# A change to a kernel

A Trainium2 kernel in raw Bass. Each change is traced through the code before it is run; then its result is given, and at the end why.

## The inputs

From the reference program:

~~~python
kernel_name = 'mk_gnn_preln_d2_gnn_r8_5d20ee'
~~~

The reference program's inputs, by name, type and shape:

~~~text
x: float32 [6250, 48]
src: int32 [200000]
dst: int32 [200000]
edge_attr_40: float32 [200000, 40]
edge_weight: float32 [200000]
node_type_119: int32 [6250]
node_vec: float32 [6250]
L0_gnn_Wq: float32 [4, 48, 48]
L0_gnn_gq: float32 [4, 48]
L0_gnn_bq: float32 [4, 48]
L0_gnn_Wk: float32 [4, 48, 48]
L0_gnn_gk: float32 [4, 48]
L0_gnn_bk: float32 [4, 48]
L0_gnn_Wm: float32 [4, 48, 48]
L0_gnn_Wu: float32 [4, 96, 48]
L0_gnn_go: float32 [4, 48]
L0_gnn_bo: float32 [4, 48]
L0_gnn_F1W: float32 [40, 48]
L0_gnn_F1b: float32 [48]
L0_gnn_F2W: float32 [48, 48]
L0_gnn_F2b: float32 [48]
L0_gnn_gn: float32 [48]
L0_gnn_bn: float32 [48]
L0_gnn_emb: float32 [119, 32]
L0_gnn_adapt: float32 [32, 32]
~~~

## The kernel

This version passes the check below. Parts that the changes do not touch are left out, as marked.

~~~python
from contextlib import ExitStack
import concourse.bass as bass
from concourse import mybir
F32, BF16, FP8, I32 = mybir.dt.float32, mybir.dt.bfloat16, mybir.dt.float8e4, mybir.dt.int32
ALU, ACT, AX = mybir.AluOpType, mybir.ActivationFunctionType, mybir.AxisListType
ds = bass.ds
N, E, H, RBF, L, G, NELEM = 6250, 200000, 48, 40, 4, 32, 119
CUT, KSTEP, ALPHA = 6.0, 5, 0.8
P = 128
NB = -(-N // P)
TAIL = N - (NB - 1) * P
NPAD = NB * P
CAP = P
EP = 125
ET = E // EP
NS = 8
SC = ET // NS
JB = 10
CELLS = NB * NB
GRID = CELLS * P
NOV = E // P
F_SRC, F_DST, F_W, F_BS, F_BD, RW = 40, 41, 42, 43, 44, 45
GC = 7
NG = NB // GC
KW = H + 1
DW = 2 * H + 1
GW = H + 1 + G
BIG = 1e30
HALF_PI = 1.5707963267948966
ENGINES = ("sync", "tensor", "vector", "scalar", "gpsimd")
def build(nc, x, src, dst, edge_attr_40, edge_weight, node_type_119, node_vec, Wq, gq, bq, Wk, gk, bk, Wm, Wu, go,
          bo, F1W, F1b, F2W, F2b, gn, bn, emb, adapt, out, debug=None):
    REC = nc.dram_tensor("edge_records", (GRID + NOV * P, RW), F32)
    OHD = nc.dram_tensor("one_hots", (NB, NG, P, 3 * GC * P // 4), F32)
    ADJ = nc.dram_tensor("adjacency", (NB, P, NB * P), BF16)
# ... lines 36 to 39 left out
    with ctx:
        def sem(name):
            return ctx.enter_context(nc.semaphore(name))
# ... lines 43 to 51 left out
            def __init__(self, name, each, owner):
                self.sem, self.each, self.owner = sem(name), each, owner
# ... lines 54 to 92 left out
        attr_flipped = Rows("gate_attributes_flipped", NG, "tensor")
        src_flipped = Rows("gate_src_flipped", NG, "tensor")
        dst_flipped = Rows("gate_dst_flipped", NG, "tensor")
        hidden = Rows("gate_hidden", NG, "tensor")
        adj_made = Rows("gate_adjacency_made", NG, "tensor")
        looked_up = Rows("gate_looked_up", NG, "tensor")
        scattered = Rows("gate_scattered", NG, "tensor")
        src_taken = Rows("gate_src_taken", NG, "scalar")
        dst_taken = Rows("gate_dst_taken", NG, "scalar")
        src_copied = Rows("gate_src_copied", NG, "scalar")
        activated = Rows("gate_activated", NG, "scalar")
        adj_taken = Rows("gate_adjacency_taken", NG, "scalar")
        first_part = Rows("gate_first_part", NG, "scalar")
        second_part = Rows("gate_second_part", NG, "scalar")
        recs_loaded = Rows("gate_records_loaded", 16, "sync")
        hots_stored = [Rows(f"gate_hots_stored_{g}", 32, "sync") for g in range(NG)]
        all_rows += [hot_src, attr_taken, mlp_taken, nodes_taken, valued, pair_made, pair_added, cut_link, row_added, angled, waved, hot_dst,
                     table_staged, first_rest, third_part, attr_flipped, src_flipped, dst_flipped, hidden, adj_made,
                     looked_up, scattered, src_taken, dst_taken, src_copied, activated, adj_taken, first_part, second_part,
                     recs_loaded, *hots_stored]
        s_cells = [[sem(f"cells_loaded_{p}_{g}") for g in range(NG)] for p in range(2)]
        def scope():
            return ExitStack()
        def sb(stack, name, shape, dt=F32):
            return stack.enter_context(nc.sbuf_tensor(name, shape, dt))
        X = sb(ctx, "X", [P, NB, H])
        HN = sb(ctx, "HN", [P, NB, H])
        ACC = sb(ctx, "ACC", [P, NB, KW])
        SMAX = sb(ctx, "SMAX", [P, NB])
        DEG = sb(ctx, "DEG", [P, NB])
        MULT = sb(ctx, "MULT", [P, NB])
        LOGM = sb(ctx, "LOGM", [P, NB])
        STAT = sb(ctx, "STAT", [P, 4, NB])
# ... lines 126 to 135 left out
        LP = sb(ctx, "LP", [P, 6, L, H])
        GN = sb(ctx, "GN", [P, 2, H])
        WQK = sb(ctx, "WQK", [H, L, 2 * H])
        WM = sb(ctx, "WM", [H, L, H])
        WU = sb(ctx, "WU", [H, L, 2, H])
# ... lines 141 to 145 left out
        psum = ctx.enter_context(nc.psum_tensor("psum", [P, 8 * 512], F32))
        def bank(b, n=1):
            return psum[:, b * 512:(b + n) * 512]
# ... lines 149 to 174 left out
        with scope() as st:
            z_row = sb(st, "z_row", [NELEM, NPAD], I32)
            z_hot = sb(st, "z_hot", [NELEM, NPAD])
            EMB = sb(st, "EMB", [NELEM, 2 * G])
            embT = sb(st, "embT", [G, NELEM])
            adapt_sb = sb(st, "adapt_sb", [G, G])
        with scope() as st:
            TD = sb(st, "TD", [P, 3, NB, DW], BF16)
            TS = sb(st, "TS", [P, 3, NB, KW], BF16)
            with scope() as s2:
                HT = sb(s2, "HT", [H, NPAD])
                AT = sb(s2, "AT", [H, NPAD])
                W1 = sb(s2, "W1", [P, NB, DW])
                W2 = sb(s2, "W2", [P, NB, DW])
            with scope() as s2:
# ... lines 190 to 207 left out
                ES = sb(s2, "ES", [P, 2, 1])
# ... lines 209 to 242 left out
        with scope() as st:
            AJ = sb(st, "AJ", [P, 2, NB, 4 * P], BF16)
# ... lines 245 to 253 left out
        def program(name, e):
            count = [0]
            def serial(steps, wait_last=False):
                for who, fn, inc in steps:
                    if who == name:
                        e.wait_ge(order, count[0])
                        fn(e).then_inc(order, inc)
                    count[0] += inc
            def barrier():
                for who in ENGINES:
                    if who == name:
                        e.wait_ge(order, count[0])
                        e.drain().then_inc(order, 1)
                    count[0] += 1
                e.wait_ge(order, count[0])
# ... lines 269 to 280 left out
            def of_row(what, c, back=0, plain=True):
                e.wait_ge(what.sem, e.snap(row, min_val=2, max_val=1 << 20) * what.each + (c - back * what.each))
                if plain:
                    e.sem_inc(absorb, 1)
            def in_turn(steps):
                off = 0
                for who, fn, inc in steps:
                    if who == name:
                        e.wait_ge(turn, e.snap(turns, min_val=1, max_val=1 << 29) + off)
                        e.sem_inc(absorb, 1)
                        fn(e).then_inc(turn, inc)
                    off += inc
                e.reg_add(turns, turns, off)
            def in_turn_end():
                e.wait_ge(turn, e.snap(turns, min_val=1, max_val=1 << 29))
                e.sem_inc(absorb, 1)
            def sy(fn): return ("sync", fn, 16)
            def po(fn): return ("gpsimd", fn, 1)
            def v(fn): return ("vector", fn, 1)
            def a(fn): return ("scalar", fn, 1)
            def t(fn): return ("tensor", fn, 1)
            def many(fns):
                def run(e):
                    for f in fns:
                        last = f(e)
                    return last
                return run
            def bc(ap, shape):
                return ap.broadcast_to(shape)
# ... lines 310 to 321 left out
                def mult_main(e):
                    with nc.allow_non_contiguous_dma(reason="one column of node values per block"):
                        return e.dma_start(MULT[:, 0:NB - 1], node_vec[0:(NB - 1) * P].rearrange("(b p) -> p b", p=P))
# ... lines 325 to 351 left out
            def count_cells():
# ... lines 353 to 374 left out
                HG = NS
# ... lines 376 to 420 left out
            def extra_count():
                e.wait_ge(order, count[0])
                e.sem_inc(absorb, 1)
                return e.value_load(n_extra[0:1, 0:1], min_val=0, max_val=NOV)
            def fill_extra():
                barrier()
                n = extra_count()
                with e.If(n > 0):
                    with e.Fori(0, n) as j:
                        in_turn([sy(lambda e: e.dma_start(rec_extra[ds(j, 1), :, :].rearrange("o p w -> (o p) w"), zeros[:, 0:RW]))])
                    in_turn_end()
                barrier()
            def place_edges():
                ITER = SC
# ... lines 435 to 439 left out
                def scattered(i):
                    e.wait_ge(s_scat[i % 10], 16 * NS * (i // 10 + 1))
# ... lines 442 to 503 left out
                        def link(ins):
                            c[0] += 1
                            ins.then_inc(s_load, 1)
                            e.wait_ge(s_load, 6 * i + c[0])
# ... lines 508 to 527 left out
            def wide(ap, w=H):
                return ap.unsqueeze(2).broadcast_to([P, NB, w])
            def every(ap, w=H):
                return ap.unsqueeze(1).broadcast_to([P, NB, w])
            def normalise(to, of, tmp, g=None, b=None):
# ... lines 533 to 547 left out
                return steps
            def split(parts, of, rest):
                return [
                    a(lambda e: e.copy(parts[0], of)),
                    v(lambda e: e.tensor_tensor(rest, of, parts[0], ALU.subtract)),
                    a(lambda e: e.copy(parts[1], rest)),
                    v(lambda e: e.tensor_tensor(parts[2], rest, parts[1], ALU.subtract)),
                ]
            def transposed(to, of):
                steps = []
                for b0 in range(0, NB, 16):
                    n = min(16, NB - b0)
                    steps += [
                        t(many([lambda e, b0=b0, k=k: e.transpose(bank(0, 4)[0:H, k * P:(k + 1) * P], of[:, b0 + k, 0:H], ident[:, :])
                                for k in range(n)])),
                        a(lambda e, b0=b0, n=n: e.copy(to[:, b0 * P:(b0 + n) * P], bank(0, 4)[0:H, 0:n * P])),
                    ]
                return steps
# ... lines 566 to 606 left out
            def after_gate():
                tot = STAT[:, 2, :]
                serial([
                    v(lambda e: e.tensor_scalar(tot, ACC[:, :, H], 1e-8, None, ALU.max)),
                    v(lambda e: e.reciprocal(STAT[:, 3, :], tot)),
                    v(lambda e: e.tensor_tensor(W1[:, :, 0:H], ACC[:, :, 0:H], wide(STAT[:, 3, :]), ALU.mult)),
                    v(lambda e: e.tensor_tensor(W1[:, :, 0:H], W1[:, :, 0:H], HN[:, :, :], ALU.add)),
                    *normalise(HN[:, :, :], W1[:, :, 0:H], W2[:, :, 0:H], GN[:, 0, :], GN[:, 1, :]),
                ])
# ... lines 616 to 658 left out
            def one(ap):
                return ap
            def bd_of(bd, k, n=1):
                return slice(bd + k, bd + k + n) if isinstance(bd, int) else ds(bd, n)
            def build_one_hots(n, ohg):
                spots = bank(0, 2)
                where = lambda f: rec[:, 0:n, f:f + 1].broadcast_to([P, n, P])
                iotas = iota_f[:, :].unsqueeze(1).broadcast_to([P, n, P])
                flip = lambda of: t(many([lambda e, c=c: e.matmul(spots[:, c * P:(c + 1) * P], of[:, c, :], ident8[:, :], start=True, stop=True) for c in range(n)]))
                take = lambda k: a(lambda e: e.activation(ohg[:, k, 0:n, :], spots[:, 0:n * P].rearrange("p (c e) -> p c e", c=n), ACT.Copy, saturate=False))
                return [
                    v(lambda e: e.tensor_tensor(ohg[:, 2, 0:n, :], iotas, where(F_SRC), ALU.is_equal, saturate=False)),
                    v(lambda e: e.tensor_tensor(oh_d[:, 0:n, :], iotas, where(F_DST), ALU.is_equal, saturate=False)),
                    flip(ohg[:, 2, :, :]), take(0), flip(oh_d[:, :, :]), take(1),
                ]
            def gather(n, spot, hot, rows, width):
                return t(many([lambda e, c=c, k=k: e.matmul(spot(c), hot[:, c, :], rows(c, k)[:, 0:width], start=k == 0, stop=k == 2)
                               for c in range(n) for k in range(3)]))
            def stage_src(bs, w=KW):
                return v(lambda e: e.tensor_copy(ts_row[:, :, 0:w], TS[:, :, ds(bs, 1), 0:w].rearrange("p k o w -> p k (o w)")))
            def stage_dst(bd, w=DW):
                return v(lambda e: e.tensor_copy(td_row[:, :, 0:w], TD[:, :, ds(bd, 1), 0:w].rearrange("p k o w -> p k (o w)")))
            def dst_rows(bd):
                return (lambda c, k: TD[:, k, bd + c, :]) if isinstance(bd, int) else (lambda c, k: td_row[:, k, :])
            src_rows = lambda c, k: ts_row[:, k, :]
            def scatter(n, hots, vals, spot):
                return t(many([lambda e, c=c: e.matmul(spot, hots[:, c, :], vals[:, c, :], start=c == 0, stop=c == n - 1) for c in range(n)]))
            d_spot = lambda c: bank(2, 2)[:, c * P:c * P + DW]
            d_all = lambda n: bank(2, 2)[:, 0:GC * P].rearrange("p (c w) -> p c w", w=P)[:, 0:n, :]
            q_spot = lambda c: bank(4)[:, c * KW:(c + 1) * KW]
            q_all = lambda n, w=KW: bank(4)[:, 0:n * KW].rearrange("p (c w) -> p c w", w=KW)[:, :, 0:w]
            def gate_values(n, ohg, bs, bd):
                both = range(0, n * P, 512)
                return [
                    t(many([lambda e, c=c: e.transpose(bank(0, 2)[0:RBF, c * P:(c + 1) * P], rec[:, c, 0:RBF], ident[:, :]) for c in range(n)])),
                    v(lambda e: e.tensor_copy(attrT[:, 0:n * P], bank(0, 2)[0:RBF, 0:n * P])),
                    t(many([lambda e, k=k: e.matmul(bank(0, 2)[0:H, k:min(k + 512, n * P)], F1[:, :], attrT[:, k:min(k + 512, n * P)], start=True, stop=True)
                            for k in both])),
                    a(lambda e: e.activation(act1[:, 0:n * P], bank(0, 2)[0:H, 0:n * P], ACT.Silu, bias=F1B[:, 0:1])),
                    t(many([f for c in range(n) for f in (
                        lambda e, c=c: e.matmul(bank(5)[:, c * H:(c + 1) * H], act1[:, c * P:(c + 1) * P], F2[0:H, :], start=True, stop=False),
                        lambda e, c=c: e.matmul(bank(5)[:, c * H:(c + 1) * H], ones_row[:, :], F2B[:, :], start=False, stop=True))])),
                    gather(n, lambda c: d_spot(c)[:, 0:GW], ohg[:, 1], dst_rows(bd), GW),
                    gather(n, lambda c: q_spot(c)[:, 0:G], ohg[:, 0], src_rows, G),
                    a(lambda e: e.copy(src_e[:, 0:n, :], q_all(n, G))),
                    v(lambda e: e.tensor_tensor(src_e[:, 0:n, :], src_e[:, 0:n, :], d_all(n)[:, :, KW:GW], ALU.mult)),
                    v(lambda e: e.tensor_reduce(cw[:, 2, 0:n], src_e[:, 0:n, :], AX.X, ALU.add)),
                    v(lambda e: e.tensor_tensor(gate[:, 0:n, :], bank(5)[:, 0:n * H].rearrange("p (c h) -> p c h", h=H),
                                                cw[:, 2, 0:n].unsqueeze(2).broadcast_to([P, n, H]), ALU.add)),
                    v(lambda e: e.tensor_tensor(gate[:, 0:n, :], gate[:, 0:n, :], d_all(n)[:, :, 0:H], ALU.mult)),
                    v(lambda e: e.scalar_tensor_tensor(cw[:, 0, 0:n], rec[:, 0:n, F_W], -1.0, rec[:, 0:n, F_W], ALU.mult, ALU.max)),
                    v(lambda e: e.tensor_scalar(cw[:, 0, 0:n], cw[:, 0, 0:n], CUT, None, ALU.min)),
                    a(lambda e: e.activation(cw[:, 1, 0:n], cw[:, 0, 0:n], ACT.Sin, bias=half_pi[:, 0:1], scale=-2 * HALF_PI / CUT)),
                    v(lambda e: e.tensor_scalar(cw[:, 1, 0:n], cw[:, 1, 0:n], 0.5, 0.5, ALU.mult, ALU.add)),
                    v(lambda e: e.scalar_tensor_tensor(cw[:, 0, 0:n], rec[:, 0:n, F_W], CUT, cw[:, 1, 0:n], ALU.is_lt, ALU.mult)),
                    v(lambda e: e.tensor_tensor(val[:, 0:n, 0:H], gate[:, 0:n, :], cw[:, 0, 0:n].unsqueeze(2).broadcast_to([P, n, H]), ALU.mult)),
                    v(lambda e: e.tensor_copy(val[:, 0:n, H:KW], d_all(n)[:, :, H:KW])),
                    a(lambda e: e.copy(os32[:, 0:n, :], ohg[:, 2, 0:n, :])),
                    scatter(n, os32, val, bank(6)[:, 0:KW]),
                    v(lambda e: e.tensor_tensor(ACC[:, ds(bs, 1), :], ACC[:, ds(bs, 1), :], bank(6)[:, 0:KW].unsqueeze(1), ALU.add)),
                ]
            def degrees(n, bd):
                return [
                    t(many([lambda e, c=c: e.matmul(bank(7)[:, c:c + 1], oh_d[:, c, :], ones8[:, :], start=True, stop=True) for c in range(n)])),
                    v(lambda e: e.tensor_tensor(DEG[:, bd_of(bd, 0, n)], DEG[:, bd_of(bd, 0, n)], bank(7)[:, 0:n], ALU.add)),
                ]
            def adjacency(ohg, bs, g):
                return [
                    t(many([lambda e, c=c: e.matmul(bank(0, 2)[:, c * P:(c + 1) * P], ohg[:, 2, c, :], oh_d[:, c, :], start=True, stop=True) for c in range(GC)])),
                    a(lambda e: e.copy(adj_out[:, :, :], bank(0, 2)[:, 0:GC * P].rearrange("p (c e) -> p c e", c=GC))),
                    sy(lambda e: e.dma_start(ADJ[ds(bs, 1), :, g * GC * P:(g + 1) * GC * P].rearrange("o p w -> (o p) w"),
                                             adj_out[:, :, :].rearrange("p c e -> p (c e)"))),
                    sy(lambda e: e.dma_start(OHD[ds(bs, 1), g, :, :].rearrange("o p w -> (o p) w"), ohg.rearrange("p k c e -> p (k c e)").bitcast(F32))),
                ]
            def load_rec(bs, g):
                return sy(lambda e: e.dma_start(rec[:, :, :].rearrange("p c w -> p (c w)"),
                                                rec_rows[ds(bs, 1), :, g * GC * RW:(g + 1) * GC * RW].rearrange("o p w -> (o p) w")))
            def extra_chunks(body):
                barrier()
                n = extra_count()
                with e.If(n > 0):
                    with e.Fori(0, n) as j:
                        in_turn([sy(lambda e: e.dma_start(rec[:, 0, :], rec_extra[ds(j, 1), :, :].rearrange("o p w -> (o p) w")))])
                        in_turn_end()
                        bs = e.value_load(rec[0:1, 0, F_BS:F_BS + 1].bitcast(I32), min_val=0, max_val=NB - 1)
                        bd = e.value_load(rec[0:1, 0, F_BD:F_BD + 1].bitcast(I32), min_val=0, max_val=NB - 1)
                        in_turn([(who, lambda e: e.drain(), 1) for who in ENGINES])
                        in_turn(body(bs, bd))
                    in_turn_end()
                barrier()
            def gate_row(b, p, now=True, then=True):
                sl = lambda r: slice(r, r + 1) if isinstance(r, int) else ds(r, 1)
                of = lambda k: k % NG
                buf = lambda k: (p + k) % 2
                par = lambda k: p if k >= 0 else 1 - p
                cols = lambda k: slice(of(k) * GC, (of(k) + 1) * GC)
                wide_a, wide_b, wide_c = bank(0, 2), bank(2, 2), bank(4, 2)
                looked = wide_c[:, 0:GC * P].rearrange("p (c w) -> p c w", w=P)
                mlp = bank(6)[:, 0:GC * H].rearrange("p (c h) -> p c h", h=H)
                counts = bank(6)[:, GC * H:GC * H + NB]
                total = bank(7)[:, 0:3 * KW]
                w_of = lambda r: recs_g[:, r, :, F_W]
                halves = [(c, min(c + 512, GC * P)) for c in range(0, GC * P, 512)]
                def until(what, k, plain=True):
                    of_row(what, of(k) + 1, back=-(k // NG), plain=plain)
                def until_row(what, k, c=1, plain=True):
                    of_row(what, c, back=-(k // NG), plain=plain)
                def stages(plan):
                    for g in range(NG):
                        for lag, fn in plan:
                            if now if g - lag >= 0 else then:
                                fn(g - lag)
                if name == "sync":
                    if now:
                        of_row(recs_loaded, 16, back=1)
                        of_row(hidden, NG, back=2)
                        e.dma_start(recs_g[:, p, :, :].rearrange("p c w -> p (c w)"),
                                    rec_rows[sl(b), :, :].rearrange("o p w -> (o p) w")).then_inc(recs_loaded.sem, 16)
                    if then:
                        for g in range(NG):
                            of_row(dst_taken, g + 1, back=1)
                            e.dma_start(OHD[sl(b - 1), g, :, :].rearrange("o p w -> (o p) w"),
                                        hots[:, g].rearrange("p k c e -> p (k c e)").bitcast(F32)).then_inc(hots_stored[g].sem, 16)
                            of_row(adj_taken, g + 1, back=1)
                            e.dma_start(ADJ[sl(b - 1), :, g * GC * P:(g + 1) * GC * P].rearrange("o p w -> (o p) w"),
                                        adjs[:, g].rearrange("p c e -> p (c e)")).then_inc(hots_stored[g].sem, 16)
                if name == "tensor":
                    def flip_attr(k):
                        until_row(recs_loaded, k, 16)
                        until(activated, k - 1)
                        for c in range(GC):
                            last = e.transpose(wide_a[0:RBF, c * P:(c + 1) * P], recs_g[:, par(k), of(k) * GC + c, 0:RBF], ident[:, :])
                        last.then_inc(attr_flipped.sem, 1)
                    def flip_src(k):
                        until(hot_src, k)
                        until(adj_taken, k - 1)
                        for c in range(GC):
                            last = e.matmul(wide_b[:, c * P:(c + 1) * P], hots[:, of(k), 2, c, :], ident8[:, :], start=True, stop=True)
                        last.then_inc(src_flipped.sem, 1)
                    def flip_dst(k):
                        until(hot_dst, k)
                        until(nodes_taken, k - 2)
                        for c in range(GC):
                            last = e.matmul(wide_c[:, c * P:(c + 1) * P], hots_dst[:, of(k), c, :], ident8[:, :], start=True, stop=True)
                        last.then_inc(dst_flipped.sem, 1)
                    def hide(k):
                        until(attr_taken, k)
                        for c, d in halves:
                            last = e.matmul(wide_a[0:H, c:d], F1[:, :], attr_t[:, buf(k), c:d], start=True, stop=True)
                        last.then_inc(hidden.sem, 1)
                    def make_adj(k):
                        until(src_taken, k)
                        for c in range(GC):
                            last = e.matmul(wide_b[:, c * P:(c + 1) * P], hots[:, of(k), 2, c, :], hots_dst[:, of(k), c, :], start=True, stop=True)
                        last.then_inc(adj_made.sem, 1)
                    def look_up(k):
                        until(activated, k)
                        until(mlp_taken, k - 1)
                        for c in range(GC):
                            e.matmul(counts[:, of(k) * GC + c:of(k) * GC + c + 1], hots_dst[:, of(k), c, :], ones8[:, :], start=True, stop=True)
                        for c in range(GC):
                            e.matmul(mlp[:, c, :], act_t[:, buf(k), c * P:(c + 1) * P], F2[:, :], start=True, stop=True)
                        until_row(table_staged, k)
                        if now or k + 1 < 0:
                            until(dst_taken, k + 1)
                        else:
                            until(nodes_taken, k - 1)
                        for c in range(GC):
                            for j in range(3):
                                e.matmul(looked[:, c, 0:GW], hots[:, of(k), 1, c, :], TD[:, j, of(k) * GC + c, 0:GW], start=j == 0, stop=j == 2)
                            for j in range(3):
                                last = e.matmul(looked[:, c, GW:GW + G], hots[:, of(k), 0, c, :], table_g[:, par(k), j, :], start=j == 0, stop=j == 2)
                        last.then_inc(looked_up.sem, 1)
                    def scatter_group(k):
                        if of(k) == 0:
                            until_row(row_added, k - NG)
                        until(third_part, k)
                        for c in range(GC):
                            last = e.matmul(total, hots[:, of(k), 2, c, :], vals3_g[:, of(k), c, :, :].rearrange("p k w -> p (k w)"),
                                            start=of(k) + c == 0, stop=of(k) * GC + c == NB - 1)
                        last.then_inc(scattered.sem, 1)
                    stages([(1, flip_attr), (1, flip_src), (1, flip_dst), (1, hide), (1, make_adj), (2, look_up), (5, scatter_group)])
                if name == "vector":
                    def link(c, ins):
                        ins.then_inc(cut_link.sem, 1)
                        of_row(cut_link, c, plain=False)
                    def make_hot(k):
                        until_row(recs_loaded, k, 16)
                        until(scattered, k - NG)
                        of_row(hots_stored[of(k)], 32, back=1 - k // NG)
                        e.tensor_tensor(hots[:, of(k), 2, :, :], iota_f[:, :].unsqueeze(1).broadcast_to([P, GC, P]),
                                        recs_g[:, par(k), cols(k), F_SRC:F_SRC + 1].broadcast_to([P, GC, P]), ALU.is_equal, saturate=False).then_inc(hot_src.sem, 1)
                        e.tensor_tensor(hots_dst[:, of(k), :, :], iota_f[:, :].unsqueeze(1).broadcast_to([P, GC, P]),
                                        recs_g[:, par(k), cols(k), F_DST:F_DST + 1].broadcast_to([P, GC, P]), ALU.is_equal, saturate=False).then_inc(hot_dst.sem, 1)
                    def take_attr(k):
                        until(attr_flipped, k)
                        until(hidden, k - 2)
                        e.tensor_copy(attr_t[:, buf(k), :], wide_a[0:RBF, 0:GC * P]).then_inc(attr_taken.sem, 1)
                    def angles(k):
                        if of(k) == 0:
                            until_row(waved, k - NG)
                            link(1, e.scalar_tensor_tensor(angle[:, :], w_of(p), -1.0, w_of(p), ALU.mult, ALU.max))
                            e.tensor_scalar(angle[:, :], angle[:, :], CUT, None, ALU.min).then_inc(angled.sem, 1)
                    def cut(k):
                        if of(k) == 0:
                            until_row(waved, k)
                            link(2, e.tensor_scalar(wave[:, :], wave[:, :], 0.5, 0.5, ALU.mult, ALU.add))
                            link(3, e.scalar_tensor_tensor(cutoff[:, p, :], w_of(p), CUT, wave[:, :], ALU.is_lt, ALU.mult))
                    def make_values(k):
                        until(src_copied, k)
                        e.tensor_tensor(pairs[:, :, :], looked[:, :, KW:GW], src_g[:, :, :], ALU.mult).then_inc(pair_made.sem, 1)
                        until(pair_made, k, plain=False)
                        e.tensor_reduce(pair_sum[:, :], pairs[:, :, :], AX.X, ALU.add).then_inc(pair_added.sem, 1)
                        until(pair_added, k, plain=False)
                        if of(k) == NG - 1:
                            e.tensor_tensor(DEG[:, :], DEG[:, :], counts, ALU.add)
                        e.tensor_tensor(gates[:, 0, :, :], mlp, pair_sum[:, :].unsqueeze(2).broadcast_to([P, GC, H]), ALU.add).then_inc(mlp_taken.sem, 1)
                        until(mlp_taken, k, plain=False)
                        until(third_part, k - NG)
                        e.tensor_copy(vals_g[:, of(k), :, H:KW], looked[:, :, H:KW])
                        e.tensor_tensor(gates[:, 1, :, :], gates[:, 0, :, :], looked[:, :, 0:H], ALU.mult).then_inc(nodes_taken.sem, 1)
                        until(nodes_taken, k, plain=False)
                        e.tensor_tensor(vals_g[:, of(k), :, 0:H], gates[:, 1, :, :], cutoff[:, par(k), cols(k)].unsqueeze(2).broadcast_to([P, GC, H]), ALU.mult).then_inc(valued.sem, 1)
                    def add_row(k):
                        if of(k) == NG - 1:
                            until(scattered, k)
                            e.tensor_reduce(sum_g[:, :], total.rearrange("p (k w) -> p w k", k=3), AX.X, ALU.add).then_inc(row_added.sem, 1)
                            of_row(row_added, 1, back=1)
                            e.tensor_tensor(ACC[:, sl(b - 1), :], ACC[:, sl(b - 1), :], sum_g[:, :].unsqueeze(1), ALU.add)
                    stages([(6, add_row), (0, make_hot), (0, angles), (1, take_attr), (1, cut), (2, make_values)])
                if name == "scalar":
                    def wave_of(k):
                        if of(k) == 0:
                            until_row(angled, k)
                            e.activation(wave[:, :], angle[:, :], ACT.Sin, bias=half_pi[:, 0:1], scale=-2 * HALF_PI / CUT).then_inc(waved.sem, 1)
                    def take_hot(j, flipped, taken, at):
                        def take(k):
                            until(flipped, k)
                            of_row(hots_stored[of(k)], 32, back=1 - k // NG)
                            e.activation(hots[:, of(k), j, :, :], at[:, 0:GC * P].rearrange("p (c e) -> p c e", c=GC), ACT.Copy, saturate=False).then_inc(taken.sem, 1)
                        return take
                    def activate(k):
                        until(hidden, k)
                        until(looked_up, k - 2)
                        e.activation(act_t[0:H, buf(k), :], wide_a[0:H, 0:GC * P], ACT.Silu, bias=F1B[:, 0:1]).then_inc(activated.sem, 1)
                    def copy_src(k):
                        until(looked_up, k)
                        until(pair_made, k - 1)
                        e.copy(src_g[:, :, :], looked[:, :, GW:GW + G]).then_inc(src_copied.sem, 1)
                    def take_adj(k):
                        until(adj_made, k)
                        e.copy(adjs[:, of(k), :, :], wide_b[:, 0:GC * P].rearrange("p (c e) -> p c e", c=GC)).then_inc(adj_taken.sem, 1)
                    def first(k):
                        until(valued, k)
                        until(scattered, k - NG)
                        e.copy(vals3_g[:, of(k), :, 0, :], vals_g[:, of(k), :, :]).then_inc(first_part.sem, 1)
                    def second(k):
                        until(first_rest, k)
                        e.copy(vals3_g[:, of(k), :, 1, :], vals_g[:, of(k), :, :]).then_inc(second_part.sem, 1)
                    stages([(0, wave_of), (1, take_hot(0, src_flipped, src_taken, wide_b)), (1, take_hot(1, dst_flipped, dst_taken, wide_c)),
                            (3, first), (4, second), (1, activate), (1, take_adj), (2, copy_src)])
                if name == "gpsimd":
                    def stage_table(k):
                        if of(k) == 0:
                            of_row(looked_up, NG, back=2)
                            e.tensor_copy(table_g[:, p, :, :], TS[:, :, sl(b), 0:G].rearrange("p k o w -> p k (o w)")).then_inc(table_staged.sem, 1)
                    def rest(k):
                        until(first_part, k)
                        e.tensor_tensor(vals_g[:, of(k), :, :], vals_g[:, of(k), :, :], vals3_g[:, of(k), :, 0, :], ALU.subtract).then_inc(first_rest.sem, 1)
                    def third(k):
                        until(second_part, k)
                        e.tensor_tensor(vals3_g[:, of(k), :, 2, :], vals_g[:, of(k), :, :], vals3_g[:, of(k), :, 1, :], ALU.subtract).then_inc(third_part.sem, 1)
                    stages([(0, stage_table), (3, rest), (4, third)])
                if now:
                    e.reg_add(row, row, 1)
            def gate_pass():
                serial([v(lambda e: e.memset(act_t[:, :, :], 1.0))])
                barrier()
                gate_row(0, 0, then=False)
                with e.Fori(0, (NB - 1) // 2) as i:
                    gate_row(i * 2 + 1, 1)
                    gate_row(i * 2 + 2, 0)
                gate_row(NB, 1, now=False)
                if name == "sync":
                    for g in range(NG):
                        of_row(hots_stored[g], 32, back=1)
                e.reg_mov(row, 2)
                extra_chunks(lambda bs, bd: [stage_src(bs, G), stage_dst(bd, GW), *build_one_hots(1, oh[:, 0]), *degrees(1, bd), *gate_values(1, oh[:, 0], bs, bd)])
            def scores(n, ohg, bs, bd, to):
                return [
                    gather(n, d_spot, ohg[:, 1], dst_rows(bd), DW),
                    gather(n, q_spot, ohg[:, 0], src_rows, KW),
                    v(lambda e: e.scalar_tensor_tensor(xk[:, 0:n, 0:RBF], rec[:, 0:n, 0:RBF], 0.1, d_all(n)[:, :, 0:RBF], ALU.mult, ALU.add)),
                    v(lambda e: e.tensor_copy(xk[:, 0:n, RBF:KW], d_all(n)[:, :, RBF:KW])),
                    v(lambda e: e.tensor_tensor(xk[:, 0:n, :], xk[:, 0:n, :], q_all(n), ALU.mult)),
                    v(lambda e: e.tensor_reduce(to, xk[:, 0:n, :], AX.X, ALU.add)),
                ]
            def running_max(n, hots, score):
                return [a(lambda e: e.activation(os32[:, 0:n, :], hots[:, 0:n, :], ACT.Copy, bias=-BIG, scale=BIG))] + [
                    v(lambda e, c=c: e.scalar_tensor_tensor(runmax[:, :], os32[:, c, :], score(c), runmax[:, :], ALU.add, ALU.max)) for c in range(n)]
            def row_max(bs):
                return [
                    t(lambda e: e.transpose(bank(6)[:, 0:P], runmax[:, :], ident[:, :])),
                    v(lambda e: e.tensor_reduce(rowmax[:, 0:1], bank(6)[:, 0:P], AX.X, ALU.max)),
                    v(lambda e: e.tensor_tensor(SMAX[:, ds(bs, 1)], SMAX[:, ds(bs, 1)], rowmax[:, 0:1], ALU.max)),
                ]
            def weights(n, hot, bs, score, es):
                r = rowmax
                return [
                    v(lambda e: e.tensor_copy(r[:, 0:1], SMAX[:, ds(bs, 1)])),
                    v(lambda e: e.tensor_copy(smax3[:, 0:1], r[:, 0:1])),
                    v(lambda e: e.tensor_tensor(r[:, 1:2], r[:, 0:1], smax3[:, 0:1], ALU.subtract)),
                    v(lambda e: e.tensor_copy(smax3[:, 1:2], r[:, 1:2])),
                    v(lambda e: e.tensor_tensor(smax3[:, 2:3], r[:, 1:2], smax3[:, 1:2], ALU.subtract)),
                    t(many([lambda e, c=c: e.matmul(bank(6)[:, 3 * c:3 * c + 3], hot(c), smax3[:, :], start=True, stop=True) for c in range(n)])),
                    v(lambda e: e.tensor_reduce(es[:, 0, 0:n], bank(6)[:, 0:3 * n].rearrange("p (c k) -> p c k", k=3), AX.X, ALU.add)),
                    v(lambda e: e.tensor_tensor(es[:, 0, 0:n], score, es[:, 0, 0:n], ALU.subtract)),
                    v(lambda e: e.tensor_scalar(es[:, 0, 0:n], es[:, 0, 0:n], 20.0, None, ALU.min)),
                    a(lambda e: e.activation(es[:, 1, 0:n], es[:, 0, 0:n], ACT.Exp)),
                ]
            def extra_max(bs, bd):
                return [stage_src(bs), stage_dst(bd), *build_one_hots(1, oh[:, 0]), *scores(1, oh[:, 0], bs, bd, S1[:, 0:1]),
                        v(lambda e: e.memset(runmax[:, :], -BIG)),
                        *running_max(1, oh[:, 0, 2], lambda c: S1[:, 0:1]), *row_max(bs)]
            def extra_sum(bs, bd):
                return [stage_src(bs), stage_dst(bd), *build_one_hots(1, oh[:, 0]), *scores(1, oh[:, 0], bs, bd, S1[:, 0:1]),
                        *weights(1, lambda c: oh[:, 0, 0, 0, :], bs, S1[:, 0:1], ES[:, :, :]),
                        v(lambda e: e.tensor_scalar(V1[:, 0, 0:H], d_spot(0)[:, KW:DW], ES[:, 1, 0:1], None, ALU.mult)),
                        v(lambda e: e.tensor_copy(V1[:, 0, H:KW], ES[:, 1, 0:1])),
                        a(lambda e: e.copy(os32[:, 0, :], oh[:, 0, 2, 0, :])),
                        scatter(1, os32, V1, bank(7)[:, 0:KW]),
                        v(lambda e: e.tensor_tensor(ACC[:, ds(bs, 1), :], ACC[:, ds(bs, 1), :], bank(7)[:, 0:KW].unsqueeze(1), ALU.add))]
            def attention_row(b, p, now=True, then=True):
                sl = lambda r: slice(r, r + 1) if isinstance(r, int) else ds(r, 1)
                q = 1 - p
                buf = lambda g: (p + g) % 2
                D = lambda g, c: bank(2 * buf(g), 2)[:, c * P:c * P + DW]
                Dall = lambda g: bank(2 * buf(g), 2)[:, 0:GC * P].rearrange("p (c w) -> p c w", w=P)
                Q = lambda g, c: bank(4 + buf(g))[:, c * KW:(c + 1) * KW]
                Qall = lambda g: bank(4 + buf(g))[:, 0:GC * KW].rearrange("p (c w) -> p c w", w=KW)
                cols = lambda g: slice(g * GC, (g + 1) * GC)
                if name == "sync" and now:
                    for g in range(NG):
                        of_row(summed, g + 1, back=2)
                        e.dma_start(cells[:, p, g].rearrange("p k c e -> p (k c e)").bitcast(F32),
                                    OHD[sl(b), g, :, :].rearrange("o p w -> (o p) w")).then_inc(s_cells[p][g], 16)
                        e.dma_start(recs[:, p, g].rearrange("p c w -> p (c w)"),
                                    rec_rows[sl(b), :, g * GC * RW:(g + 1) * GC * RW].rearrange("o p w -> (o p) w")).then_inc(s_cells[p][g], 16)
                if name == "tensor":
                    def gathers(g):
                        if g == 0:
                            of_row(staged, 1)
                        if g >= 2:
                            of_row(multiplied, g - 1)
                            of_row(carried, g - 1)
                        else:
                            of_row(multiplied, g - 1 + NG, back=1)
                            of_row(carried, g - 1 + NG, back=1)
                        e.wait_ge(s_cells[p][g], e.snap(loads[p], min_val=0, max_val=1 << 16) * 32 + 32)
                        e.sem_inc(absorb, 1)
                        for c in range(GC):
                            for k in range(3):
                                e.matmul(D(g, c), cells[:, p, g, 1, c, :], TD[:, k, g * GC + c, :], start=k == 0, stop=k == 2)
                        for c in range(GC):
                            for k in range(3):
                                last = e.matmul(Q(g, c), cells[:, p, g, 0, c, :], ts2[:, p, k, :], start=k == 0, stop=k == 2)
                        last.then_inc(gathered.sem, 1)
                    def flip():
                        of_row(combined, 1, back=1)
                        e.transpose(bank(6)[:, 0:P], slot_top[:, :], ident[:, :]).then_inc(flipped.sem, 1)
                    def gather_max():
                        of_row(parted, 4, back=1)
                        for c in range(NB):
                            last = e.matmul(bank(6)[:, P + 3 * c:P + 3 * c + 3], cells[:, q, c // GC, 0, c % GC, :], top3[:, :], start=True, stop=True)
                        last.then_inc(max_gathered.sem, 1)
                    def sums(g):
                        if g == 0:
                            of_row(added, 1, back=2)
                        of_row(weighted, g + 1, back=1)
                        for c in range(GC):
                            last = e.matmul(bank(7)[:, 0:3 * KW], cells[:, q, g, 2, c, :], values3[:, g * GC + c, :, :].rearrange("p k w -> p (k w)"),
                                            start=g + c == 0, stop=g * GC + c == NB - 1)
                        last.then_inc(summed.sem, 1)
                    plan = [(gathers, 0), (flip,), (gathers, 1), (gather_max,), (gathers, 2), (gathers, 3), (gathers, 4), (sums, 0),
                            (sums, 1), (gathers, 5), (sums, 2), (sums, 3), (gathers, 6), (sums, 4), (sums, 5), (sums, 6)]
                    for f, *x in plan:
                        if now if f is gathers else then:
                            f(*x)
                if name == "vector":
                    links = [0]
                    def link(ins):
                        links[0] += 1
                        ins.then_inc(dve_link.sem, 1)
                        of_row(dve_link, links[0], plain=False)
                    def score_cells(g):
                        of_row(gathered, g + 1)
                        x1, x2 = xks[:, 0], xks[:, 1]
                        e.scalar_tensor_tensor(x1[:, :, 0:RBF], recs[:, p, g, :, 0:RBF], 0.1, Dall(g)[:, :, 0:RBF], ALU.mult, ALU.add)
                        link(e.tensor_copy(x1[:, :, RBF:KW], Dall(g)[:, :, RBF:KW]))
                        ins = e.tensor_tensor(x2, x1, Qall(g), ALU.mult)
                        ins.then_inc(multiplied.sem, 1)
                        of_row(multiplied, g + 1, plain=False)
                        link(e.tensor_reduce(score[:, p, cols(g)], x2, AX.X, ALU.add))
                    def max_cells(g):
                        of_row(masked, g + 1)
                        for c in range(GC):
                            s1 = score[:, p, g * GC + c:g * GC + c + 1]
                            if g == 0:
                                last = e.tensor_scalar(slot_max[:, c, :], mask[:, buf(g), c, :], s1, None, ALU.add)
                            else:
                                last = e.scalar_tensor_tensor(slot_max[:, c, :], mask[:, buf(g), c, :], s1, slot_max[:, c, :], ALU.add, ALU.max)
                        last.then_inc(maxed.sem, 1)
                    def take_max():
                        of_row(flipped, 1, back=1)
                        e.tensor_reduce(top[:, 0:1], bank(6)[:, 0:P], AX.X, ALU.max).then_inc(row_maxed.sem, 1)
                        of_row(row_maxed, 1, back=1, plain=False)
                        e.tensor_tensor(top[:, 1:2], top[:, 0:1], SMAX[:, sl(b - 1)], ALU.max).then_inc(row_maxed.sem, 1)
                    def fold_max():
                        of_row(max_gathered, 1, back=1)
                        e.tensor_reduce(edge_top[:, 0, :], bank(6)[:, P:P + 3 * NB].rearrange("p (c k) -> p c k", k=3), AX.X, ALU.add).then_inc(folded.sem, 1)
                    def add_row():
                        of_row(summed, NG, back=1)
                        e.tensor_reduce(row_sum[:, :], bank(7)[:, 0:3 * KW].rearrange("p (k w) -> p w k", k=3), AX.X, ALU.add).then_inc(added.sem, 1)
                        of_row(added, 1, back=1)
                        e.tensor_tensor(ACC[:, sl(b - 1), :], ACC[:, sl(b - 1), :], row_sum[:, :].unsqueeze(1), ALU.add)
# ... lines 1084 to 1091 left out
                    if then:
                        add_row()
                    if now:
                        of_row(maxed, NG, plain=False)
                        e.tensor_reduce(slot_top[:, :], slot_max[:, :, :].rearrange("p c n -> p n c"), AX.X, ALU.max).then_inc(combined.sem, 1)
                if name == "scalar":
                    def carry(g):
                        if g == 0:
                            of_row(summed, NG, back=2)
                        of_row(multiplied, g + 1)
                        e.copy(values[:, p, cols(g), 0:H], Dall(g)[:, :, KW:DW]).then_inc(carried.sem, 1)
                    def mask_cells(g):
                        of_row(gathered, g + 1)
                        if g >= 2:
                            of_row(maxed, g - 1)
                        else:
                            of_row(maxed, g - 1 + NG, back=1)
                        e.activation(mask[:, buf(g), :, :], cells[:, p, g, 2, :, :], ACT.Copy, bias=-BIG, scale=BIG).then_inc(masked.sem, 1)
                    def raise_weights():
                        of_row(bounded, 2, back=1)
                        e.activation(values[:, q, :, H:KW], edge_top[:, 2, :].unsqueeze(2), ACT.Exp).then_inc(raised.sem, 1)
                    def high(g):
                        of_row(scaled, g + 1, back=1)
                        of_row(summed, g + 1, back=2)
                        e.copy(values3[:, cols(g), 0, :], values[:, q, cols(g), :]).then_inc(high_part.sem, 1)
                    def middle(g):
                        of_row(less_high, g + 1, back=1)
                        e.copy(values3[:, cols(g), 1, :], values[:, q, cols(g), :]).then_inc(middle_part.sem, 1)
# ... lines 1120 to 1127 left out
                    def chained(what, c, ins):
                        ins.then_inc(what.sem, 1)
                        of_row(what, c, back=1, plain=True)
# ... lines 1131 to 1144 left out
                        def scale(g):
                            of = values[:, q, cols(g), :]
                            e.tensor_tensor(of[:, :, 0:H], of[:, :, 0:H], of[:, :, H:KW].broadcast_to([P, GC, H]), ALU.mult).then_inc(scaled.sem, 1)
                        def take_high(g):
                            of_row(high_part, g + 1, back=1)
                            e.tensor_tensor(values[:, q, cols(g), :], values[:, q, cols(g), :], values3[:, cols(g), 0, :], ALU.subtract).then_inc(less_high.sem, 1)
                        def take_middle(g):
                            of_row(middle_part, g + 1, back=1)
                            e.tensor_tensor(values3[:, cols(g), 2, :], values[:, q, cols(g), :], values3[:, cols(g), 1, :], ALU.subtract).then_inc(weighted.sem, 1)
# ... lines 1154 to 1163 left out
            def attention_pass():
                extra_chunks(extra_max)
                attention_row(0, 0, then=False)
                with e.Fori(0, (NB - 1) // 2) as i:
                    attention_row(i * 2 + 1, 1)
                    attention_row(i * 2 + 2, 0)
                attention_row(NB, 1, now=False)
                extra_chunks(extra_sum)
            def spread_setup():
                serial([
                    v(lambda e: e.tensor_tensor(X[:, :, :], X[:, :, :], HN[:, :, :], ALU.add)),
                    *normalise(HN[:, :, :], X[:, :, :], mm[:, :, :]),
                    v(lambda e: e.tensor_scalar(HN[:, :, :], HN[:, :, :], 0.0, None, ALU.max)),
                    a(lambda e: e.activation(STAT[:, 0, :], DEG[:, :], ACT.Sqrt)),
                    v(lambda e: e.reciprocal(dinv[:, :], STAT[:, 0, :])),
                    v(lambda e: e.tensor_tensor(g_f[:, :, :], HN[:, :, :], wide(dinv[:, :]), ALU.mult)),
                ])
            tiles = [(b, min(4, NB - b)) for b in range(0, NB, 4)]
            def spread_extra(bs, bd):
                hot = lambda to, f: v(lambda e: e.tensor_tensor(to[:, :], iota_f[:, :], rec_l[:, f:f + 1].broadcast_to([P, P]), ALU.is_equal))
                return [
                    hot(ohs_l, F_SRC), hot(ohd_l, F_DST),
                    t(lambda e: e.transpose(bank(4)[:, 0:P], ohs_l[:, :], ident[:, :])),
                    a(lambda e: e.copy(ohsT_l[:, :], bank(4)[:, 0:P])),
                    v(lambda e: e.tensor_copy(val_l[:, :], g_f[:, ds(bs, 1), :].rearrange("p o h -> p (o h)"))),
                    t(lambda e: e.matmul(bank(5)[:, 0:H], ohsT_l[:, :], val_l[:, :], start=True, stop=True)),
                    a(lambda e: e.copy(val_l[:, :], bank(5)[:, 0:H])),
                    t(lambda e: e.matmul(bank(6)[:, 0:H], ohd_l[:, :], val_l[:, :], start=True, stop=True)),
                    v(lambda e: e.tensor_tensor(mm[:, ds(bd, 1), :], mm[:, ds(bd, 1), :], bank(6)[:, 0:H].unsqueeze(1), ALU.add)),
                ]
# ... lines 1194 to 1237 left out
            def store():
                serial([
                    v(lambda e: e.tensor_tensor(X[:, :, :], X[:, :, :], mm[:, :, :], ALU.add)),
                    sy(lambda e: e.dma_start(out[0:(NB - 1) * P, :].rearrange("(b p) h -> p b h", p=P), X[:, 0:NB - 1, :])),
                    sy(lambda e: e.dma_start(out[(NB - 1) * P:N, :], X[0:TAIL, NB - 1, :])),
                ])
# ... lines 1244 to 1280 left out
def kernel(x, src, dst, edge_attr_40, edge_weight, node_type_119, node_vec, L0_gnn_Wq, L0_gnn_gq, L0_gnn_bq, L0_gnn_Wk,
# ... lines 1282 to 1295 left out
    args = {name: nc.dram_tensor(f"in_{name}", a.shape, mybir.dt.from_np(a.dtype), kind="ExternalInput").ap()
            for name, a in arrays.items()}
    out = nc.dram_tensor("out", (N, H), F32, kind="ExternalOutput").ap()
# ... lines 1299 to 1302 left out
~~~

## The check

Each version is built for the chip and then run in the instruction-level simulator with its race detector on. The run must end, and the outputs must be finite and agree with the reference within bounds. A version can fail by a data race, a semaphore race, a deadlock, NaN or inf, wrong values, a read of memory that it has not written, or a refusal by the build. The simulator fills memory that was never written with NaN and refuses most reads of bytes that still belong to an earlier tile. The race detector takes semaphore waits and drains, with what follows from them, as order. Queue order serves between TensorE's matmuls and transposes, except in the row-tile case below; on another engine it does not order a compute instruction's write after an earlier compute instruction's read, whatever the distance. It also counts as data races, when nothing orders them, two engines on one PSUM bank and 32-partition quadrant, reads included; two matmuls from different row tiles of one tiling mode into one bank and quadrant; and two Pool instructions in which different Q7 cores both read or both write the same 16 partitions, the cores being counted from each operand's start partition. A wait on an engine's compute instruction covers its earlier compute instructions. Most reads of SBUF or PSUM bytes last written under another tensor's name are refused, padding included.

## Change 1, to the kernel above

~~~diff
--- before.py
+++ after.py
@@ -811,13 +811,14 @@
                         for c in range(GC):
                             last = e.matmul(wide_b[:, c * P:(c + 1) * P], hots[:, of(k), 2, c, :], hots_dst[:, of(k), c, :], start=True, stop=True)
                         last.then_inc(adj_made.sem, 1)
-                    def look_up(k):
+                    def finish_mlp(k):
                         until(activated, k)
                         until(mlp_taken, k - 1)
                         for c in range(GC):
                             e.matmul(counts[:, of(k) * GC + c:of(k) * GC + c + 1], hots_dst[:, of(k), c, :], ones8[:, :], start=True, stop=True)
                         for c in range(GC):
                             e.matmul(mlp[:, c, :], act_t[:, buf(k), c * P:(c + 1) * P], F2[:, :], start=True, stop=True)
+                    def look_up(k):
                         until_row(table_staged, k)
                         if now or k + 1 < 0:
                             until(dst_taken, k + 1)
@@ -837,7 +838,7 @@
                             last = e.matmul(total, hots[:, of(k), 2, c, :], vals3_g[:, of(k), c, :, :].rearrange("p k w -> p (k w)"),
                                             start=of(k) + c == 0, stop=of(k) * GC + c == NB - 1)
                         last.then_inc(scattered.sem, 1)
-                    stages([(1, flip_attr), (1, flip_src), (1, flip_dst), (1, hide), (1, make_adj), (2, look_up), (5, scatter_group)])
+                    stages([(1, flip_src), (1, flip_attr), (2, finish_mlp), (1, flip_dst), (1, make_adj), (1, hide), (2, look_up), (4, scatter_group)])
                 if name == "vector":
                     def link(c, ins):
                         ins.then_inc(cut_link.sem, 1)
@@ -856,6 +857,7 @@
                         e.tensor_copy(attr_t[:, buf(k), :], wide_a[0:RBF, 0:GC * P]).then_inc(attr_taken.sem, 1)
                     def angles(k):
                         if of(k) == 0:
+                            until_row(recs_loaded, k, 16)
                             until_row(waved, k - NG)
                             link(1, e.scalar_tensor_tensor(angle[:, :], w_of(p), -1.0, w_of(p), ALU.mult, ALU.max))
                             e.tensor_scalar(angle[:, :], angle[:, :], CUT, None, ALU.min).then_inc(angled.sem, 1)
@@ -885,7 +887,7 @@
                             e.tensor_reduce(sum_g[:, :], total.rearrange("p (k w) -> p w k", k=3), AX.X, ALU.add).then_inc(row_added.sem, 1)
                             of_row(row_added, 1, back=1)
                             e.tensor_tensor(ACC[:, sl(b - 1), :], ACC[:, sl(b - 1), :], sum_g[:, :].unsqueeze(1), ALU.add)
-                    stages([(6, add_row), (0, make_hot), (0, angles), (1, take_attr), (1, cut), (2, make_values)])
+                    stages([(5, add_row), (0, angles), (3, make_values), (1, take_attr), (0, make_hot), (1, cut)])
                 if name == "scalar":
                     def wave_of(k):
                         if of(k) == 0:
@@ -915,8 +917,8 @@
                     def second(k):
                         until(first_rest, k)
                         e.copy(vals3_g[:, of(k), :, 1, :], vals_g[:, of(k), :, :]).then_inc(second_part.sem, 1)
-                    stages([(0, wave_of), (1, take_hot(0, src_flipped, src_taken, wide_b)), (1, take_hot(1, dst_flipped, dst_taken, wide_c)),
-                            (3, first), (4, second), (1, activate), (1, take_adj), (2, copy_src)])
+                    stages([(3, copy_src), (1, take_hot(0, src_flipped, src_taken, wide_b)),
+                            (1, take_hot(1, dst_flipped, dst_taken, wide_c)), (3, first), (1, take_adj), (1, activate), (3, second), (0, wave_of)])
                 if name == "gpsimd":
                     def stage_table(k):
                         if of(k) == 0:
@@ -928,7 +930,7 @@
                     def third(k):
                         until(second_part, k)
                         e.tensor_tensor(vals3_g[:, of(k), :, 2, :], vals_g[:, of(k), :, :], vals3_g[:, of(k), :, 1, :], ALU.subtract).then_inc(third_part.sem, 1)
-                    stages([(0, stage_table), (3, rest), (4, third)])
+                    stages([(0, stage_table), (3, rest), (3, third)])
                 if now:
                     e.reg_add(row, row, 1)
             def gate_pass():
~~~

### Trace

1. Hunks in order.
- `look_up` is split. `finish_mlp` (counts and `mlp`, bank 6) keeps the waits on `activated` and `mlp_taken`; `look_up` keeps `table_staged` and `dst_taken`/`nodes_taken` (banks 4-5).
- The tensor plan is reordered, with scatter lag 5→4 (bank 7).
- `angles` gains a `recs_loaded` wait.
- The vector plan is reordered: `add_row` 6→5, `make_values` 2→3.
- The scalar plan is reordered: `copy_src` 2→3, `second` 4→3, `wave_of` last.
- gpsimd `third` goes 4→3.

2. Numbers: NB=49, GC=7, NG=7. Let T be a global tick, 7 per row. At T:
- PE: flip_src(T-1), flip_attr(T-1), finish_mlp(T-2), flip_dst(T-1), make_adj(T-1), hide(T-1), look_up(T-2), scatter(T-4).
- Vector: add_row(T-5), angles(T), make_values(T-3), take_attr(T-1), make_hot(T), cut(T-1).
- Scalar: copy_src(T-3), take src/dst(T-1), first(T-3), take_adj(T-1), activate(T-1), second(T-3), wave(T).
- Pool: stage, rest(T-3), third(T-3).

3. Does a middle tick close a cycle? copy_src(T-3) needs looked_up(T-3) from PE tick T-1 and pair_made(T-4). make_values(T-3) then runs, giving mlp_taken and nodes_taken(T-3), which finish_mlp(T-2) and flip_dst(T-1) need. flip_attr(T-1) sits before finish_mlp, so take_attr(T-1) is fed. take src follows flip_src, and make_adj follows src_taken. hide needs attr_taken(T-1), which needs only flip_attr and hidden(T-3). look_up(T-2) needs dst_taken(T-1), fed by flip_dst. first needs valued(T-3); rest, second and third follow. Each wait points to an earlier item, so there is no cycle.

4. Row boundary: scatter of group 0 is at row tick 4 and waits `row_added` of the previous row. add_row(k=-1) is at vector tick 4, first in its tick, on scattered(-1) from PE tick 3. It closes. `sl(b - 1)` is right, since with lag 5 `of(k) == 6` occurs only at k=-1.

5. First and last trips. Row 0 has `then=False`, so negative k is skipped. At g=2, finish_mlp(0) waits activated(0) and the previous-row value of mlp_taken; the initial counts are in left-out lines and the form is unchanged. In the last row, look_up(-2) waits dst_taken(-1), and look_up(-1) waits nodes_taken(-2), from vector tick 1. scatter(-1) is at g=3 and add_row(-1) at g=4, both inside seven ticks.

6. Can bank 6 be written while Vector reads it? `DEG ... counts` and the `mlp` read both precede or carry `mlp_taken`, and finish_mlp(T-2) waits mlp_taken(T-3). Vector's later steps read only `looked`. Visibility of mlp(T-3) follows from looked_up(T-3), later on PE. The Trainium skill's PSUM page demands guarding by bank and quadrant, and these waits do so.

7. Banks 4-5: flip_dst(T-1) overwrites looked(T-3). It waits nodes_taken(T-3), after Vector's reads and after src_copied(T-3). ACT's copy_src(T-3) against Vector's make_values(T-4): look_up(T-3) came behind flip_dst(T-2), hence behind nodes_taken(T-4). Ordered.

8. Banks 0-3 and 7: flip_attr waits activated(T-2), hide waits attr_taken, flip_src waits adj_taken(T-2), make_adj waits src_taken. Bank 7 has scattering only, released by `row_added`. The `total` accumulation is not cleared by finish_mlp's start flags, since those are in bank 6.

9. Vector's write after read on `gates[:, 1]`: does anything order the previous `valued`? ACT ran first(T-4), waiting valued(T-4), at tick T-1, before copy_src(T-3); `until(src_copied, k)` carries that. `pairs`, `pair_sum` and `gates[:, 0]` have their own waits.

10. `cutoff[:, p]` is rewritten at row tick 1; the last reader from two rows back was make_values(-1) at tick 2 of the previous row. make_hot(6) of the previous row waits that group's `scattered`, which follows valued. Ordered. The new value is ready before make_values(0) at tick 3.

11. `angles` now reads `recs_g` before make_hot; the added `until_row(recs_loaded, k, 16)` covers it. Sync's load for row b needs hidden(6) of b-2 and stores of b-2, all by tick 7(b-1), so no cycle. That hidden implies attr_taken(6), issued after make_hot(6), so record reuse is safe.

12. Other reuse: act_t has two buffers and activate waits looked_up(k-2), later than finish_mlp(k-2). `vals_g` waits third_part(k-7), with k=-3 giving -10: group 4, back 2, correct. `adjs` is rewritten after the `hots_stored` wait in take_hot, still ahead of take_adj. Pool's third reads rest's output only through second_part, which follows first_rest. `wave` is rewritten after angled, which follows cut_link 3.

13. No fault was found. The riskiest access is finish_mlp's early write into bank 6, closed by `until(mlp_taken, k - 1)`; next is the early read in `angles`, closed by its new wait. The forecast is a pass.

Verdict before the run: it passes the check (chance of passing: 92 in 100).

### Result

The version passed the check.

## Why change 1 passed

A near version deadlocked:

~~~text
DeadlockException: Deadlock detected!
simulate(): machine quiescent with 5 timeline(s) still parked — deadlock:
  Core 0: ACT waits for DVE, DVE waits for ACT.
  The program has branches, so an instruction said to be still to come may never run.
  Core 0: ACT is stuck at I-56828 (EventSemaphore, just before kernel.py:894): gate_angles (Sem157) is 3 and must be >= 4. DVE I-46711 (TensorScalarPtr, kernel.py:862) would add 1, but comes 30 instructions after I-46617, where DVE is stuck; 1 more instruction would add to it.
[cut]
~~~

From that version to this one:

~~~diff
--- before.py
+++ after.py
@@ -858,4 +858,5 @@
                     def angles(k):
                         if of(k) == 0:
+                            until_row(recs_loaded, k, 16)
                             until_row(waved, k - NG)
                             link(1, e.scalar_tensor_tensor(angle[:, :], w_of(p), -1.0, w_of(p), ALU.mult, ALU.max))
@@ -887,5 +888,5 @@
                             of_row(row_added, 1, back=1)
                             e.tensor_tensor(ACC[:, sl(b - 1), :], ACC[:, sl(b - 1), :], sum_g[:, :].unsqueeze(1), ALU.add)
-                    stages([(5, add_row), (3, make_values), (1, take_attr), (0, make_hot), (0, angles), (1, cut)])
+                    stages([(5, add_row), (0, angles), (3, make_values), (1, take_attr), (0, make_hot), (1, cut)])
                 if name == "scalar":
                     def wave_of(k):
@@ -917,6 +918,6 @@
                         until(first_rest, k)
                         e.copy(vals3_g[:, of(k), :, 1, :], vals_g[:, of(k), :, :]).then_inc(second_part.sem, 1)
-                    stages([(0, wave_of), (3, copy_src), (1, take_hot(0, src_flipped, src_taken, wide_b)),
-                            (1, take_hot(1, dst_flipped, dst_taken, wide_c)), (3, first), (1, take_adj), (1, activate), (3, second)])
+                    stages([(3, copy_src), (1, take_hot(0, src_flipped, src_taken, wide_b)),
+                            (1, take_hot(1, dst_flipped, dst_taken, wide_c)), (3, first), (1, take_adj), (1, activate), (3, second), (0, wave_of)])
                 if name == "gpsimd":
                     def stage_table(k):
~~~

The easiest place to break was the first tick of a row. There `wave_of(0)` waits for `angled`, which `angles(0)` raises, and `make_values(-3)` waits for `src_copied`, which `copy_src(-3)` raises.

In the near version Scalar had `(0, wave_of)` ahead of `(3, copy_src)`, and Vector had `(3, make_values)` ahead of `(0, angles)`. Each queue therefore stopped before the instruction that the other needed. Row 0 escapes because `then=False` skips negative `k`. With `row` starting at 2, as the message's count bears out, row 0 needs 3 and row 1 needs 3 + 1 = 4. The message agrees: `gate_angles` is 3 and must be >= 4, and the missing increment comes 30 instructions after the one where DVE is stuck. That stuck wait is likely `until(src_copied, k)`; the message does not name it.

The passing order puts `(0, angles)` before `(3, make_values)` and `(0, wave_of)` last. By the code either move alone breaks this cycle; neither alone was run. In the kernel before the change, `angles` also stood ahead of `make_values`, which made the early `wave_of` safe. The deciding rule comes from the code and the message: an engine stopped at a wait does not reach a later increment in its own program.

On a chip. No chip run of this version is shown, and a pass in the simulator leaves that open.

The trace in hindsight. The forecast was right. Step 3 decided it: it correctly followed `copy_src`, `make_values`, `first`, `rest`, `second` and `third`. Its "so there is no cycle" is true, but it never placed `wave_of` or `angles` in the queues, and that pair is where the near version stopped. Step 12 mentions `angled` only for reuse of `wave`. Step 13 ranked the bank 6 write as riskiest, so the real deadlock risk stayed unexamined. The recounts hold: k=-10 gives group 4, back 2; `add_row(-1)` runs at tick 4; `finish_mlp(T-2)` waits for `mlp_taken(T-3)`. Step 5 left the initial counts to left-out lines. The pass settles its doubts about deadlock and reuse in the simulator only.

To carry over. When stages with different lags are reordered in per-engine queues, check every pair of opposite cross-engine waits at the first tick of the second row, where stages for negative indices first run, including stages that run only once per row.
